# Splitting expert 0's row gather in two around the store of the last chunk, with new warm-up matmul counts on the tensor engine

A Trainium2 kernel in raw Bass, reviewed for correctness before it was run.

## The reference

~~~python
import numpy as np
import jax
import jax.numpy as jnp
def _softmax(x, axis=-1):
    return jax.nn.softmax(x, axis=axis)
def _gelu(x):
    return jax.nn.gelu(x, approximate=True)
def _silu(x):
    return jax.nn.silu(x)
def _sigmoid(x):
    return jax.nn.sigmoid(x)
def _layernorm(x, axis=-1, eps=1e-05):
    m = jnp.mean(x, axis=axis, keepdims=True)
    v = jnp.var(x, axis=axis, keepdims=True)
    return (x - m) / jnp.sqrt(v + eps)
def _scatter_add(tgt, idx, src, axis=0):
    return tgt.at[idx].add(src)
def _segment_sum(src, seg, n):
    return jax.ops.segment_sum(src, seg, n)
kernel_name = 'mk_adaln_ffn_d1_seqx_r2_eb3615'
def setup_inputs(seed: int=0):
    np.random.seed(seed)
    _w = jnp.asarray
    def _rec_inputs():
        import jax
        import jax.numpy as jnp
        _rk = jax.random.key(seed)
        x = -0.0003929 + 0.9999 * jax.random.normal(jax.random.fold_in(_rk, 1), (4, 1024, 512), jnp.float32)
        _lenS = 1024 - jax.random.randint(jax.random.fold_in(_rk, 7), (4,), 0, max(1, 1024 // 4) + 1, jnp.int32)
        _lenS2 = 1024 - jax.random.randint(jax.random.fold_in(_rk, 8), (4,), 0, max(1, 1024 // 4) + 1, jnp.int32)
        itok_B_0_63 = jax.random.randint(jax.random.fold_in(_rk, 11), (4,), 0, 64, jnp.int32)
        return (x, itok_B_0_63)
    x, itok_B_0_63 = _rec_inputs()
    def _L0_cond_setup():
        import jax, jax.numpy as jnp
        import numpy as np
        NUM_CATEGORIES = 64
        INPUT_DIM = 512
        HIDDEN_DIM = 512
        B = 128
        S = 64
        key = jax.random.key(seed)
        kx, kc, kw = jax.random.split(key, 3)
        x = jax.random.normal(kx, (B, S, INPUT_DIM), dtype=jnp.float32)
        cat_ids = jax.random.randint(kc, (B,), 0, NUM_CATEGORIES, dtype=jnp.int32)
        W = 0.02 * jax.random.normal(kw, (NUM_CATEGORIES, INPUT_DIM, HIDDEN_DIM), dtype=jnp.float32)
        b = jnp.zeros((NUM_CATEGORIES, HIDDEN_DIM), dtype=jnp.float32)
        return {'x': x, 'cat_ids': cat_ids, 'W': W, 'b': b}
    _L0_cond_all = _L0_cond_setup()
    _L0_cond_in = {k: v for k, v in _L0_cond_all.items() if k in ('W', 'b')}
    del _L0_cond_all
    def _L0_ffn_setup():
        import math
        import jax, jax.numpy as jnp
        import numpy as np
        B, S, D, F, E = (8, 1024, 512, 2048, 8)
        CAPACITY_FACTOR = 1.0
        key = jax.random.key(seed)
        k1, k2, k3, k4 = jax.random.split(key, 4)
        x = jax.random.normal(k1, (B, S, D), dtype=jnp.float32)
        Wr = jax.random.normal(k2, (D, E), dtype=jnp.float32) * (1.0 / math.sqrt(D))
        W1 = jax.random.normal(k3, (E, D, F), dtype=jnp.float32) * (1.0 / math.sqrt(D))
        W2 = jax.random.normal(k4, (E, F, D), dtype=jnp.float32) * (1.0 / math.sqrt(F))
        return {'x': x, 'Wr': Wr, 'W1': W1, 'W2': W2}
    _L0_ffn_all = _L0_ffn_setup()
    _L0_ffn_in = {k: v for k, v in _L0_ffn_all.items() if k in ('Wr', 'W1', 'W2')}
    del _L0_ffn_all
    return {'x': x, 'itok_B_0_63': itok_B_0_63, 'L0_cond_W': _L0_cond_in['W'], 'L0_cond_b': _L0_cond_in['b'], 'L0_ffn_Wr': _L0_ffn_in['Wr'], 'L0_ffn_W1': _L0_ffn_in['W1'], 'L0_ffn_W2': _L0_ffn_in['W2']}
def reference(x, itok_B_0_63, L0_cond_W, L0_cond_b, L0_ffn_Wr, L0_ffn_W1, L0_ffn_W2):
    import jax
    import jax.numpy as jnp
    def _L0_cond_ref(x, cat_ids, W, b):
        import jax, jax.numpy as jnp
        import numpy as np
        NUM_CATEGORIES = 64
        INPUT_DIM = 512
        HIDDEN_DIM = 512
        B = 128
        S = 64
        selected_W = W[cat_ids]
        selected_b = b[cat_ids]
        out = jnp.einsum('bsd,bdh->bsh', x, selected_W) + selected_b[:, None, :]
        return out
    def _L0_ffn_ref(x, Wr, W1, W2):
        import math
        import jax, jax.numpy as jnp
        import numpy as np
        B, S, D, F, E = (8, 1024, 512, 2048, 8)
        CAPACITY_FACTOR = 1.0
        b, s, d = x.shape
        t = b * s
        cap = max(math.ceil(t * CAPACITY_FACTOR / E), 1)
        xf = x.reshape(t, d)
        probs = jax.nn.softmax(xf.astype(jnp.float32) @ Wr, axis=-1)
        eidx = jnp.argmax(probs, axis=-1)
        p_tok = jnp.take_along_axis(probs, eidx[:, None], axis=1)[:, 0]
        onehot = jax.nn.one_hot(eidx, E, dtype=jnp.int32)
        rank_all = jnp.cumsum(onehot, axis=0) - onehot
        rank = jnp.take_along_axis(rank_all, eidx[:, None], axis=1)[:, 0]
        keep = rank < cap
        slot = jnp.where(keep, rank, cap)
        dispatch = jnp.zeros((E, cap + 1), dtype=jnp.int32).at[eidx, slot].set(jnp.arange(t, dtype=jnp.int32))
        valid = jnp.zeros((E, cap + 1), dtype=bool).at[eidx, slot].set(keep)
        dispatch = dispatch[:, :cap]
        valid = valid[:, :cap]
        xe = xf[dispatch]
        h = jnp.maximum(jnp.einsum('ecd,edf->ecf', xe, W1), 0.0)
        ye = jnp.einsum('ecf,efd->ecd', h, W2)
        pe = p_tok[dispatch]
        ye = ye * (pe * valid.astype(ye.dtype))[:, :, None]
        y = jnp.zeros((t, d), dtype=x.dtype).at[dispatch.reshape(-1)].add(ye.reshape(E * cap, d).astype(x.dtype))
        return y.reshape(b, s, d)
    x = x + _L0_ffn_ref(_L0_cond_ref(x, itok_B_0_63, L0_cond_W, L0_cond_b), L0_ffn_Wr, L0_ffn_W1, L0_ffn_W2)
    return x
_drawn_inputs = setup_inputs
def setup_inputs(seed=0):
    import zlib
    import numpy as np
    out = dict(_drawn_inputs(seed))
    spreads = {'L0_cond_b': (0.0, 0.1)}
    factors = {}
    for name, (base, spread) in spreads.items():
        noise = np.random.default_rng([zlib.crc32(name.encode()), seed]).standard_normal(out[name].shape)
        drawn = base * np.exp(spread * noise) if base else spread * noise
        out[name] = jnp.asarray(drawn.astype(out[name].dtype))
    for name, factor in factors.items():
        out[name] = (out[name] * factor).astype(out[name].dtype)
    return out
~~~

## The kernel before

This version passed the check below.

Parts that the change does not touch are left out, as marked.

~~~python
import concourse.bass as bass
from concourse import mybir
from contextlib import ExitStack
def moe_kernel(nc, x, x_t, cat, cond_w, cond_wt, cond_b, cond_br, w_r, w_1, w_2, out, h_rows):
    f32, f32r = mybir.dt.float32, mybir.dt.float32r
    bf16, f16, u32 = mybir.dt.bfloat16, mybir.dt.float16, mybir.dt.uint32
    ALU = mybir.AluOpType
    ACTF = mybir.ActivationFunctionType
    AX = mybir.AxisListType
    P = 128
    TOKENS, D = x.shape
    E = w_r.shape[1]
    F = w_1.shape[2]
    CATS = cond_w.shape[0]
    BATCH = cat.shape[1]
    CAP = TOKENS // E
    DK = D // P
    CH = 512
    TPC = CH // P
    NCH = TOKENS // CH
    NT = TOKENS // P
    CPB = NCH // BATCH
    SB = CAP // P
    FT = F // P
    QF = CH // P
    QN = F // CH
    HB = 2 * QF
    HI, LO = 0, 1
    TPB = TPC * CPB
    G = 32
    M_TURN = [4, 9, 14, 19]
    M_SUM = [5, 10, 15, 20]
    ROUTE = [6, 7, 11, 12, 16, 17, 21, 22]
    CHOOSE = [8, 13, 18, 23]
    PLACE = [9, 14, 19, 25]
    FILL = [11, 16, 21, 27]
    SPLIT_X = [None, None, (3, 4), (6, 7), (10, 11), (15, 16), (20, 21), (22, 24)]
    SPLIT_W = [None, (4, 4, 5, 5), (10, 11, 12, 12), (16, 17, 17, 20)]
    KEEP_FIRST, KEEP_GATHER, KEEP_BLOCK = 14, 20, 2
    SPLIT_W1 = [NT - 8, NT - 5]
    TURN = {2 * QF - 1: (0, 1), 3 * QF - 1: (2, 3)}
    Q = 6
    SKIP = 2 * TOKENS
    G = 32
    NG = CAP // G
    NQ = P // G
    ctx = ExitStack()
    with ctx:
        def sb(name, shape, dt):
            return ctx.enter_context(nc.sbuf_tensor(name, shape, dt))
        def sem(name):
            return ctx.enter_context(nc.semaphore(name))
        stage = sb("stage", [P, 4, DK, CH], f32)
        with nc.sbuf_tensor("x_more", [P, 2, DK, CH], f32) as x_more:
            pass
        w1s = [sb(f"w1_split{n}", [P, 2, DK, CH], f32r) for n in (1, 0)][::-1]
        w2s = sb("w2_split", [P, 2, 2, DK, CH], f32r)
        xts = sb("xt_split", [P, 4, 2, DK, CH], f32r)
        x_in = [stage[:, 2, :, :], stage[:, 3, :, :], x_more[:, 0, :, :], x_more[:, 1, :, :]]
        hts = xts[:, 2:4, :, :, :].rearrange("p c a (h r) n -> p (c a h) r n", r=2)
        rows = sb("rows", [P, 2, TPC, D], f32)
        b_rows = sb("b_rows", [P, BATCH, D], f32)
        select = sb("select", [P, TPB, CAP], bf16)
        logits_t = sb("logits_t", [P, CPB, P], f32)
        m_rows = sb("m_rows", [P, P], f32)
        ident = sb("ident", [P, P], f32)
        iota_c = sb("iota_c", [P, CAP], f16)
        before = sb("before", [P, P], bf16)
        ones = sb("ones", [P, P], bf16)
        wr32 = sb("wr32", [P, DK, G], f32)
        m32 = sb("m32", [P, 2, DK, G], f32)
        b_col = sb("b_col", [P, BATCH, DK], f32)
        cat_sb = sb("cat_sb", [1, BATCH], mybir.dt.int32)
        bias_g = sb("bias_g", [P, BATCH], f32)
        zeros = sb("zeros", [P, CH], bf16)
        first_e = sb("first_e", [P, TPB, E], f32)
        top = sb("top", [P, TPB], f32)
        diff = sb("diff", [P, TPB, E], f32)
        score = sb("score", [P, TPB, E], f32)
        best = sb("best", [P, TPB], f32)
        onehot = sb("onehot", [P, TPB, E], bf16)
        count = sb("count", [P, 2, E], bf16)
        added = sb("added", [P, E], f32)
        expo = sb("expo", [P, TPB, E], f32)
        total = sb("total", [P, TPB], f32)
        prob = sb("prob", [P, TPB], f32)
        rest = sb("rest", [P, TPB], f32)
        payload = sb("payload", [P, NT, Q], bf16)
        packed = sb("packed", [P, TPB, E, Q], bf16)
        ranks = sb("ranks", [P, TPB, E], f32)
        place_all = sb("place_all", [P, NT], f32)
        drop_f = sb("drop_f", [P, NT], f32)
        drop_all = sb("drop_all", [P, NT], u32)
        table = sb("table", [P, SB, E, Q], f32)
        tok_f = sb("tok_f", [P, E, SB], f32)
        hole = sb("hole", [P, E, SB], f32)
        tok_all = sb("tok_all", [P, E, SB], u32)
        put_all = sb("put_all", [P, E, SB], u32)
        p_low = sb("p_low", [P, E, SB], f32)
        part = sb("part", [P, 1], f32)
        spread_w = sb("spread_w", [P, NQ, NQ, G], f32)
        idx_all = sb("idx_all", [P, E, NG], u32)
        p_all = sb("p_all", [P, E, SB], f32)
        p_cur = sb("p_cur", [P, SB], f32)
        y_ps = ctx.enter_context(nc.psum_tensor("y_ps", [P, SB, D], f32))
        acc_ps = ctx.enter_context(nc.psum_tensor("acc_ps", [P, 2, CH], f32))
        tp_ps = ctx.enter_context(nc.psum_tensor("tp_ps", [P, 2, CH], f32))
        cond_ps = [acc_ps[:, 0, :], acc_ps[:, 1, :], tp_ps[:, 1, :]]
        def cond_bank(n):
            return y_ps[:, 3, :] if n == TPC - 1 else cond_ps[n if n < TPC else (n - TPC) % 3]
        table_ps = y_ps[:, 0, 0:SB * E * Q].rearrange("p (s n) -> p s n", s=SB)
        turned_ps = y_ps[:, 1, 0:CPB * P].rearrange("p (c n) -> p c n", c=CPB)
        tok_ps = y_ps[:, 1, 0:CPB * P].rearrange("p (t g) -> p t g", t=TPB)[:, :, 0:E]
        rank_ps = y_ps[:, 2, 0:TPB * E]
        idx_ps = y_ps[:, 1, 0:NQ * E * SB].rearrange("p (q e s) -> p q e s", q=NQ, e=E)
        m_ps = y_ps[:, 3, 0:P]
        bias_ps = y_ps[:, 3, P:P + BATCH]
        turn_ps = tp_ps[:, 0, 0:P]
        s_cat = sem("cat_loaded")
        s_const = sem("small_loaded")
        s_wr0 = sem("wr_zeroed")
        s_brow = [sem(f"bias_rows{b}_loaded") for b in range(BATCH)]
        s_x0 = [sem(f"first_xt_block{k}") for k in range(DK)]
        s_w0 = [sem(f"first_cond_block{k}") for k in range(DK)]
        s_stage = [sem(f"stage{n}_full") for n in range(4)]
        s_xin = [s_stage[2], s_stage[3], sem("xt_in2_full"), sem("xt_in3_full")]
        s_mask = sem("masks_made")
# ... lines 128 to 166 left out
        s_y = sem("y_ps_read")
        s_hg = [sem(f"h_gathered{n}") for n in range(SB)]
        s_rows = sem("h_rows_here")
        s_xg = sem("x_gathered")
        s_put = sem("scattered")
        A_LOADS = [BATCH, BATCH - 1, 1, 2]
        w1_v = w_1.rearrange("e (k p) f -> p e k f", p=P)
        w2_v = w_2.rearrange("e (q k p) d -> p (e q) k d", p=P, k=DK)
        xt_v = x_t.rearrange("(k p) n -> p k n", p=P)
        h_parts = h_rows.rearrange("n (a d) -> (n a) d", a=NQ)
        h_quart = rows[:, 0, :, :].rearrange("p t d -> p (t d)")
        x_v = x.rearrange("(e t p) d -> p e t d", p=P, t=BATCH)
        h_v = h_rows.rearrange("(c t p) d -> p c t d", p=P, t=TPC)
        block = ctx.enter_context(nc.Block(no_gpsimd_drain=True))
        @block.sync
        def _(sp):
            def load_w1(e, q, slot):
                sp.dma_start(stage[:, slot, :, :],
                             w1_v[:, bass.ds(e, 1), :, q * CH:(q + 1) * CH].rearrange("p o k f -> p (o k) f")
                             ).then_inc(s_stage[slot], 16)
            def load_w2(n, slot):
                sp.dma_start(stage[:, 2 + slot, :, :],
                             w2_v[:, bass.ds(n, 1), :, :].rearrange("p o k d -> p (o k) d")
                             ).then_inc(s_stage[2 + slot], 16)
            sp.dma_start(cat_sb[0:1, :], cat).then_inc(s_cat, 16)
# ... lines 192 to 195 left out
            def cond_view(b):
                return cond_w[bass.ds(cats[b], 1), :, :].rearrange("o (k p) h -> p (o k) h", p=P)
            for k in range(DK):
                if k >= DK // 2:
                    sp.dma_start(stage[:, 2, k, :], xt_v[:, k, 0:CH]).then_inc(s_x0[k], 16)
                sp.dma_start(stage[:, 1, k, :], cond_view(0)[:, k, :]).then_inc(s_w0[k], 16)
            def load_cond_wt(b):
                sp.dma_start(stage[:, 0, :, :], cond_wt[bass.ds(cats[b], 1), :, :].rearrange(
                    "o (p k) d -> p (o k) d", p=P)).then_inc(s_stage[0], 16)
            def load_xt(c):
                sp.dma_start(x_in[c % 4], xt_v[:, :, c * CH:(c + 1) * CH]).then_inc(s_xin[c % 4], 16)
            def load_bias_rows(b):
                sp.dma_start(b_rows[:, b, :], cond_br[bass.ds(cats[b], 1), :].to_broadcast([P, D])
                             ).then_inc(s_brow[b], 16)
            load_xt(1)
# ... lines 211 to 215 left out
            for b in range(BATCH):
                sp.dma_start(b_col[:, b, :], cond_b[bass.ds(cats[b], 1), :].rearrange("o (p k) -> p (o k)", p=P)
                             ).then_inc(s_const, 16)
            def load_next_xt(c):
# ... lines 220 to 237 left out
            load_cond_wt(2)
            load_next_xt(6)
            load_next_xt(7)
            load_cond(3)
            sp.wait_ge(s_turn, 3)
            load_cond_wt(3)
            sp.wait_ge(s_xlo, DK + 2 * (NCH - 4))
            sp.wait_ge(s_lt, NCH - 3)
            load_w2(0, 0)
            sp.wait_ge(s_turn, BATCH)
            load_w1(0, 0, 0)
            sp.wait_ge(s_wlo, DK * BATCH)
            load_w1(0, 1, 1)
            sp.wait_ge(s_xlo, DK + 2 * (NCH - 3))
            sp.wait_ge(s_lt, NCH - 2)
            load_w2(1, 1)
            for t in range(TPC):
                sp.wait_ge(s_accf, TPC * (NCH - 1) + t + 1)
                sp.dma_start(h_v[:, NCH - 1, t, :], rows[:, (NCH - 1) % 2, t, :]).then_inc(s_hlast, 16)
            def load_x_rows(e):
                sp.dma_start(b_rows[:, :, :], x_v[:, bass.ds(e, 1), :, :].rearrange("p o t d -> p (o t) d")
                             ).then_inc(s_xrow, 16)
            def load_later(e, q):
                later = q + 2
                sp.wait_ge(s_w1lo, e * (2 * QN) + 2 * (q + 1))
                load_w1(e + later // QN, later % QN, q % 2)
                sp.wait_ge(s_w2lo, e * (2 * QN) + 2 * (q + 1))
                load_w2(e * QN + later, q % 2)
            for s in range(SB):
                sp.wait_ge(s_hg[s], 16)
            with sp.Fori(0, E - 1) as e:
                for q in range(QN):
                    load_later(e, q)
                    if q == 1:
                        sp.wait_ge(s_xfree, e + 1)
                        load_x_rows(e)
            for q in range(QN - 2):
                load_later(E - 1, q)
            sp.wait_ge(s_xfree, E)
            load_x_rows(E - 1)
            sp.wait_ge(s_w1lo, 2 * (E * QN - 1))
            sp.sem_inc(s_stage[0], 16)
        @block.gpsimd
        def _(pool):
            nc.gpsimd.memset(ones[:, :], 1.0).then_inc(s_mask, 1)
            nc.gpsimd.memset(zeros[:, :], 0.0).then_inc(s_mask, 1)
            nc.gpsimd.memset(wr32[:, :, :], 0.0).then_inc(s_wr0, 1)
            nc.gpsimd.memset(m32[:, :, :, :], 0.0).then_inc(s_wr0, 1)
            nc.gpsimd.memset(ident[:, :], 0.0).then_inc(s_mask, 1)
            nc.gpsimd.memset(before[:, :], 1.0).then_inc(s_mask, 1)
            nc.gpsimd.memset(payload[:, :, :], 1.0).then_inc(s_mask, 1)
            nc.gpsimd.memset(count[:, 0, :], 0.0).then_inc(s_mask, 1)
            pool.wait_ge(s_mask, 6)
            nc.gpsimd.affine_select(out=ident[:, :], in_=ident[:, :], compare_op=ALU.not_equal, fill=1.0,
                                    base=0, pattern=[[-1, P]], channel_multiplier=1).then_inc(s_mask, 1)
            nc.gpsimd.affine_select(out=before[:, :], in_=before[:, :], compare_op=ALU.is_gt, fill=0.0,
                                    base=0, pattern=[[1, P]], channel_multiplier=-1).then_inc(s_mask, 1)
            nc.gpsimd.iota(iota_c[:, :], pattern=[[1, CAP]], base=0, channel_multiplier=0,
                           allow_small_or_imprecise_dtypes=True).then_inc(s_mask, 1)
            nc.gpsimd.iota(first_e[:, :, :], pattern=[[0, TPB], [-1, E]], base=E, channel_multiplier=0,
                           allow_small_or_imprecise_dtypes=True).then_inc(s_mask, 1)
            nc.gpsimd.iota(payload[:, :, 0], pattern=[[1, NT]], base=0, channel_multiplier=0,
                           allow_small_or_imprecise_dtypes=True).then_inc(s_mask, 1)
            nc.gpsimd.iota(payload[:, :, 1], pattern=[[0, NT]], base=0, channel_multiplier=1,
                           allow_small_or_imprecise_dtypes=True).then_inc(s_mask, 1)
            pool.wait_ge(s_mask, 12)
            nc.gpsimd.tensor_copy(spread_w[:, :, :, :], ident[:, :].rearrange("p (q g) -> p q g", q=NQ)
                                  .unsqueeze(2).to_broadcast([P, NQ, NQ, G])).then_inc(s_mask, 1)
            for c in range(NCH - 1):
                pool.wait_ge(s_accf, TPC * (c + 1))
                pool.dma_start(h_v[:, c, :, :], rows[:, c % 2, :, :]).then_inc(s_hst[c % 2], 16)
            def gather(which, source, e, done):
                for s in range(SB):
                    pool.indirect_dma_start(
                        out=rows[:, which, s, :], out_offset=None, in_=source,
                        in_offset=bass.IndirectOffsetOnAxis(ap=tok_all[:, e, s:s + 1], axis=0),
                        bounds_check=TOKENS - 1, oob_is_err=False).then_inc(done[s], 16)
            def gather_quarters(e):
                for t in range(NG):
                    pool.indirect_dma_start(
                        out=h_quart[:, t * P:(t + 1) * P], out_offset=None, in_=h_parts,
                        in_offset=bass.IndirectOffsetOnAxis(ap=idx_all[:, e, t:t + 1], axis=0),
                        bounds_check=NQ * TOKENS - 1, oob_is_err=False).then_inc(s_hq, 16)
            pool.wait_ge(s_idx, 1)
            pool.wait_ge(s_hst[0], 16 * (NCH // 2))
            pool.wait_ge(s_hst[1], 16 * (NCH // 2 - 1))
            pool.wait_ge(s_hlast, 16 * TPC)
            pool.sem_inc(s_xfree, 1)
            gather(0, h_rows, 0, s_hg)
            pool.wait_ge(s_tp, DK)
            pool.wait_ge(s_quart, 1)
            gather_quarters(1)
            gather(1, x, 0, [s_xg] * SB)
            for e in range(E):
                pool.wait_ge(s_hq, 16 * NG * min(e + 1, E - 1))
                pool.sem_inc(s_rows, 1)
                if e + 2 < E:
                    pool.wait_ge(s_tp, DK * (e + 2))
                    gather_quarters(e + 2)
                pool.wait_ge(s_xrow, 16 * (e + 1))
                for t in range(BATCH):
                    pool.indirect_dma_start(
                        out=out, out_offset=bass.IndirectOffsetOnAxis(ap=drop_all[:, BATCH * e + t:BATCH * e + t + 1],
                                                                      axis=0),
                        in_=b_rows[:, t, :], in_offset=None,
                        bounds_check=TOKENS - 1, oob_is_err=False).then_inc(s_drop, 16)
                for s in range(SB):
                    pool.wait_ge(s_y, SB * e + s + 2)
                    pool.indirect_dma_start(
                        out=out, out_offset=bass.IndirectOffsetOnAxis(ap=put_all[:, e, s:s + 1], axis=0),
                        in_=rows[:, 1, s, :], in_offset=None,
                        bounds_check=TOKENS - 1, oob_is_err=False).then_inc(s_put, 16)
                pool.wait_ge(s_put, 16 * SB * (e + 1))
                pool.wait_ge(s_drop, 16 * BATCH * (e + 1))
                pool.sem_inc(s_xfree, 1)
                if e + 1 < E:
                    gather(1, x, e + 1, [s_xg] * SB)
        @block.scalar
        def _(act):
# ... lines 357 to 366 left out
            def split_cond(b, k):
                if b == 0:
                    act.wait_ge(s_w0[k], 16)
                else:
                    act.wait_ge(s_stage[1], 16 * b)
                if b >= 2:
# ... lines 373 to 398 left out
            for k in range(DK // 2):
                act.dma_start(stage[:, 2, k, :], xt_v[:, k, 0:CH]).then_inc(s_x0[k], 16)
            for k, w in ((0, None), (1, 0), (2, 1), (3, 2), (None, 3)):
                if k is not None:
                    split_first(k)
                if w is not None:
                    split_cond(0, w)
            for h in range(2):
                split_xt(1, h)
            for n in range(NT):
                if n in M_TURN:
                    copy_turned(M_TURN.index(n))
                if n in ROUTE:
                    copy_logits(ROUTE.index(n))
                if n in CHOOSE:
                    exps(CHOOSE.index(n))
                for c in range(2, NCH):
                    for h in range(2):
# ... lines 417 to 422 left out
                if n in SPLIT_W1:
                    split_w1(SPLIT_W1.index(n), 16 * (A_LOADS[0] + 1), 0)
            def split_xe(n, par, k, bank):
                act.wait_ge(s_tp, n + 1)
# ... lines 427 to 429 left out
            with act.Fori(0, E // 2) as pair:
                for par in range(2):
                    for j in range(FT):
# ... lines 433 to 437 left out
                        if m < 2:
                            slot = (q + 1) % 2
                            split_w1(m, pair * (16 * QN) + 16 * ((par * QN + q + 1) // 2 + 1 + A_LOADS[slot]), slot)
                        else:
                            slot = q % 2
                            split_w2(m - 2, pair * (16 * QN) + 16 * ((par * QN + q) // 2 + 1 + A_LOADS[2 + slot]), slot)
# ... lines 444 to 447 left out
        def _(dve):
            chained = [0]
            def then(ins):
                chained[0] += 1
                ins.then_inc(s_dve, 1)
# ... lines 453 to 473 left out
            def store_h(c, t):
# ... lines 475 to 478 left out
                if n % (TPC * CPB) == 0:
                    dve.wait_ge(s_brow[c // CPB], 16)
                nc.vector.tensor_tensor(rows[:, c % 2, t, :], cond_bank(n), b_rows[:, c // CPB, :],
                                        ALU.add).then_inc(s_accf, 1)
            def wide(v):
                return v.unsqueeze(2).to_broadcast([P, TPB, E])
            def choose(b):
                dve.wait_ge(s_lg, b + 1)
                then(nc.vector.tensor_reduce(top[:, :], tok_ps, AX.X, ALU.max))
                if b >= 1:
                    dve.wait_ge(s_exp, b)
# ... lines 490 to 493 left out
                dve.wait_ge(s_diff, b + 1)
                then(nc.vector.scalar_tensor_tensor(score[:, :, :], diff[:, :, :], 0.0, first_e[:, :, :],
                                                    ALU.is_equal, ALU.mult))
                then(nc.vector.tensor_reduce(best[:, :], score[:, :, :], AX.X, ALU.max))
                if b >= 1:
                    dve.wait_ge(s_rank, b)
                then(nc.vector.tensor_tensor(onehot[:, :, :], score[:, :, :], wide(best[:, :]), ALU.is_equal))
                then(nc.vector.tensor_reduce(added[:, :], onehot[:, :, :].rearrange("p t e -> p e t"),
                                             AX.X, ALU.add))
                nc.vector.tensor_tensor(count[:, 1 - b % 2, :], count[:, b % 2, :], added[:, :], ALU.add
                                        ).then_inc(s_oh, 1)
            def place(b):
                tiles = slice(TPB * b, TPB * (b + 1))
                dve.wait_ge(s_exp, b + 1)
                then(nc.vector.tensor_reduce(total[:, :], expo[:, :, :], AX.X, ALU.add))
                then(nc.vector.reciprocal(prob[:, :], total[:, :]))
                then(nc.vector.tensor_copy(payload[:, tiles, 3], prob[:, :]))
                then(nc.vector.tensor_tensor(rest[:, :], prob[:, :], payload[:, tiles, 3], ALU.subtract))
                then(nc.vector.tensor_copy(payload[:, tiles, 4], rest[:, :]))
                then(nc.vector.tensor_tensor(payload[:, tiles, 5], rest[:, :], payload[:, tiles, 4], ALU.subtract))
                if b >= 1:
                    dve.wait_ge(s_tab, b)
                nc.vector.tensor_tensor(packed[:, :, :, :],
                                        onehot[:, :, :].unsqueeze(3).to_broadcast([P, TPB, E, Q]),
                                        payload[:, tiles, :].unsqueeze(2).to_broadcast([P, TPB, E, Q]),
                                        ALU.mult)
                dve.wait_ge(s_rank, b + 1)
                then(nc.vector.tensor_tensor(ranks[:, :, :], rank_ps.rearrange("p (t e) -> p t e", t=TPB),
                                             onehot[:, :, :], ALU.mult))
                then(nc.vector.tensor_reduce(place_all[:, tiles], ranks[:, :, :], AX.X, ALU.add))
                for t in range(TPB):
                    last = nc.vector.tensor_scalar(select[:, t, :], iota_c[:, :], place_all[:, TPB * b + t:TPB * b + t + 1], None,
                                                   ALU.is_equal)
                last.then_inc(s_sel, 1)
            def split_w1(half, count, slot):
                dve.wait_ge(s_w1hi, count)
                ks = slice(2 * half, 2 * half + 2)
                nc.vector.tensor_tensor(w1s[slot][:, LO, ks, :], stage[:, slot, ks, :],
                                        w1s[slot][:, HI, ks, :].bitcast(f32), ALU.subtract).then_inc(s_w1lo, 1)
            def split_w2(half, count, slot):
                dve.wait_ge(s_w2hi, count)
                ks = slice(2 * half, 2 * half + 2)
                nc.vector.tensor_tensor(w2s[:, slot, LO, ks, :], stage[:, 2 + slot, ks, :],
                                        w2s[:, slot, HI, ks, :].bitcast(f32), ALU.subtract).then_inc(s_w2lo, 1)
            def make_tables():
                by_e = "p s e -> p e s"
                dve.wait_ge(s_tab, BATCH)
                then(nc.vector.tensor_copy(table[:, :, :, :].rearrange("p s e q -> p s (e q)"),
                                           table_ps))
                then(nc.vector.scalar_tensor_tensor(tok_f[:, :, :], table[:, :, :, 0].rearrange(by_e), float(P),
                                                    table[:, :, :, 1].rearrange(by_e), ALU.mult, ALU.add))
                then(nc.vector.tensor_copy(tok_all[:, :, :], tok_f[:, :, :]))
                then(nc.vector.scalar_tensor_tensor(drop_f[:, :], payload[:, :, 0], float(P), payload[:, :, 1],
                                                    ALU.mult, ALU.add))
                then(nc.vector.tensor_scalar(place_all[:, :], place_all[:, :], float(CAP), float(SKIP),
                                             ALU.is_lt, ALU.mult))
                then(nc.vector.tensor_tensor(drop_f[:, :], drop_f[:, :], place_all[:, :], ALU.add))
                then(nc.vector.tensor_copy(drop_all[:, :], drop_f[:, :]))
                then(nc.vector.tensor_scalar(hole[:, :, :], table[:, :, :, 2].rearrange(by_e), -float(SKIP),
                                             float(SKIP), ALU.mult, ALU.add))
                then(nc.vector.tensor_tensor(put_all[:, :, :], tok_f[:, :, :], hole[:, :, :], ALU.add))
                then(nc.vector.tensor_tensor(p_low[:, :, :], table[:, :, :, 4].rearrange(by_e),
                                             table[:, :, :, 5].rearrange(by_e), ALU.add))
                nc.vector.tensor_tensor(p_all[:, :, :], table[:, :, :, 3].rearrange(by_e), p_low[:, :, :],
                                        ALU.add).then_inc(s_idx, 1)
            for a in range(NQ):
                last = nc.vector.memset(part[a * G:(a + 1) * G, :], float(a))
            then(last)
            dve.wait_ge(s_mask, 13)
            for k, w in ((0, None), (1, 0), (2, 1), (3, 2), (None, 3)):
                if k is not None:
                    split_first(k)
                if w is not None:
                    split_cond(0, w)
            for h in range(2):
                split_xt(1, h)
            for n in range(NT):
                store_h(n // TPC, n % TPC)
                if n in M_SUM:
                    copy_m(M_SUM.index(n))
                if n in CHOOSE:
                    choose(CHOOSE.index(n))
                if n in PLACE:
                    place(PLACE.index(n))
                for c in range(2, NCH):
                    for h in range(2):
# ... lines 580 to 585 left out
                if n in SPLIT_W1:
                    split_w1(SPLIT_W1.index(n), SPLIT_W1.index(n) + 1, 0)
                if n == FILL[-1] + 1:
                    make_tables()
# ... lines 590 to 593 left out
            dve.wait_ge(s_spread, 1)
            nc.vector.tensor_scalar(idx_all[:, :, :].rearrange("p e (s q) -> p q e s", q=NQ), idx_ps, float(NQ),
                                    part[:, 0:1], ALU.mult, ALU.add).then_inc(s_quart, 1)
            for k in range(DK):
                split_xe(k, 0, k, y_ps[:, k, :])
# ... lines 599 to 604 left out
            with dve.Fori(0, E // 2) as pair:
                for par in range(2):
                    e = pair * 2 + par
                    for j in range(FT):
# ... lines 609 to 615 left out
                        if m < 2:
                            split_w1(m, halves + m + 3, (q + 1) % 2)
                        else:
                            split_w2(m - 2, halves + m - 1, q % 2)
                        if j in TURN:
# ... lines 621 to 626 left out
                    dve.wait_ge(s_y, e * SB + 1)
                    nc.vector.tensor_copy(p_cur[:, :], p_all[:, bass.ds(e, 1), :].rearrange("p o s -> p (o s)")
                                          ).then_inc(s_pcur, 1)
                    dve.wait_ge(s_pcur, e + 1)
                    dve.wait_ge(s_xg, e * 64 + 64)
                    for s in range(SB):
                        dve.wait_ge(s_f2, e * SB + s + 1)
                        nc.vector.scalar_tensor_tensor(rows[:, 1, s, :], y_ps[:, s, :], p_cur[:, s:s + 1],
                                                       rows[:, 1, s, :], ALU.mult, ALU.add).then_inc(s_y, 1)
        @block.tensor
        def _(pe):
            PARTS = ((HI, HI), (HI, LO), (LO, HI))
            def m_turn(b):
                pe.wait_ge(s_stage[0], 16 * (b + 1))
                if b == 0:
                    pe.wait_ge(s_const, 16 * (BATCH + 1))
                    pe.wait_ge(s_wr0, 2)
                    pe.wait_ge(s_accf, TPC)
                else:
                    pe.wait_ge(s_ltc, CPB * b)
                    pe.wait_ge(s_mcopy, b)
# ... lines 648 to 679 left out
            def rank_of(b):
# ... lines 681 to 683 left out
                nc.tensor.matmul(rank_ps, before[:, :], onehot[:, :, :].rearrange("p t e -> p (t e)"),
                                 start=True, stop=False)
                for t in range(TPB - 1):
                    later = TPB - 1 - t
                    nc.tensor.matmul(rank_ps[:, (t + 1) * E:], ones[:, :],
                                     onehot[:, t:t + 1, :].to_broadcast([P, later, E]),
                                     start=False, stop=False)
                nc.tensor.matmul(rank_ps, ones[:, :],
                                 count[:, b % 2, :].unsqueeze(1).to_broadcast([P, TPB, E]),
                                 start=False, stop=True).then_inc(s_rank, 1)
            def fill_table(b):
                pe.wait_ge(s_sel, b + 1)
                for t in range(TPB):
                    for s in range(SB):
                        last = nc.tensor.matmul(table_ps[:, s, :], select[:, t, s * P:(s + 1) * P],
                                                packed[:, t, :, :].rearrange("p e q -> p (e q)"),
                                                start=False, stop=(b, t, s) == (BATCH - 1, TPB - 1, SB - 1))
                last.then_inc(s_tab, 1)
            def open_table():
                nc.tensor.matmul(table_ps.rearrange("p s n -> p (s n)"), ones[:, :], zeros[:, 0:SB * E * Q],
                                 start=True, stop=False)
            def first_tiles():
                for k in range(DK):
                    for a, w in PARTS:
# ... lines 708 to 710 left out
                        elif w == LO:
                            pe.wait_ge(s_wlo, k + 1)
                        else:
                            pe.wait_ge(s_xlo, k + 1)
                        if k == DK - 1:
                            continue
                        for t in range(TPC):
                            nc.tensor.matmul(cond_bank(t), xts[:, 0, a, k, t * P:(t + 1) * P], w2s[:, 0, w, k, :],
                                             start=(k == 0 and (a, w) == (HI, HI)), stop=False)
                for t in range(TPC):
                    for a, w in PARTS:
                        last = nc.tensor.matmul(cond_bank(t), xts[:, 0, a, DK - 1, t * P:(t + 1) * P],
                                                w2s[:, 0, w, DK - 1, :], start=False, stop=(a, w) == (LO, HI))
                    last.then_inc(s_acc, 1)
            def cond_tile(c, t):
                n = TPC * c + t
                if t == 0:
                    pe.wait_ge(s_xlo, DK + 2 * c)
                    pe.wait_ge(s_wlo, DK * (c // CPB + 1))
                pe.wait_ge(s_accf, n - 3 if n < TPC + 3 else n - 2)
                for k in range(DK):
                    for a, w in PARTS:
# ... lines 733 to 736 left out
                last.then_inc(s_acc, 1)
            def keep_warm(times):
                for _ in range(times):
                    nc.tensor.matmul(acc_ps[:, 1, :], ones[:, :], zeros[:, :], start=True, stop=True)
            pe.wait_ge(s_mask, 2)
            keep_warm(KEEP_FIRST)
            first_tiles()
            pe.wait_ge(s_mask, 13)
            open_table()
            for n in range(TPC, NT):
                cond_tile(n // TPC, n % TPC)
                if n in FILL:
                    fill_table(FILL.index(n))
                if n in M_TURN:
                    m_turn(M_TURN.index(n))
                if n in M_SUM:
                    m_sum(M_SUM.index(n))
                if n in ROUTE:
                    route(ROUTE.index(n))
                if n in CHOOSE:
                    by_token(CHOOSE.index(n))
                if n in PLACE:
                    rank_of(PLACE.index(n))
            def transpose_block(bank, s, k):
                return nc.tensor.transpose(bank[:, s * P:(s + 1) * P], rows[:, 0, s, :].rearrange(
                    "p (r b) -> p b r", b=DK)[:, k, :], ident[:, :])
            def spread(q):
                return nc.tensor.matmul(idx_ps[:, q, :, :].rearrange("p e s -> p (e s)"),
                                        spread_w[:, q, :, :].rearrange("p a g -> p (a g)"),
                                        tok_f[:, :, :].rearrange("p e s -> p (e s)"), start=True, stop=True)
            pe.wait_ge(s_idx, 1)
            for q in range(NQ):
                last = spread(q)
            last.then_inc(s_spread, 1)
            pe.wait_ge(s_accf, NT)
            keep_warm(KEEP_GATHER)
            pe.wait_ge(s_quart, 1)
            for s in range(SB):
                pe.wait_ge(s_hg[s], 16)
                for k in range(DK):
                    last = transpose_block(y_ps[:, k, :], s, k)
                    if s == SB - 1:
                        last.then_inc(s_tp, 1)
                if s < SB - 1:
                    keep_warm(KEEP_BLOCK)
            with pe.Fori(0, E // 2) as pair:
                for par in range(2):
                    def second(q):
                        pe.wait_ge(s_w2lo, pair * (4 * QN) + 2 * (par * QN + q + 1))
                        if q == 0:
                            pe.wait_ge(s_y, pair * (2 * SB) + par * SB + 1)
                        pe.wait_ge(s_accf, NT + pair * (2 * FT) + par * FT + QF * (q + 1))
                        for s in range(SB):
                            for jj in range(QF):
                                j = q * QF + jj
                                for a, w in PARTS:
                                    last = nc.tensor.matmul(y_ps[:, s, :], hts[:, j % HB, a, s * P:(s + 1) * P],
                                                            w2s[:, q % 2, w, jj, :],
                                                            start=(j == 0 and (a, w) == (HI, HI)),
                                                            stop=(j == FT - 1 and (a, w) == (LO, HI)))
                            if q == QN - 1:
                                last.then_inc(s_f2, 1)
                    for j in range(FT):
                        slot, jj = (j // QF) % 2, j % QF
                        tile = pair * (2 * FT) + par * FT + j
                        if jj == 0:
                            pe.wait_ge(s_w1lo, pair * (4 * QN) + 2 * (par * QN + j // QF + 1))
                        pe.wait_ge(s_accf, NT - 1 + tile)
                        for k in range(DK):
                            if j == 0:
                                pe.wait_ge(s_xelo, pair * (2 * DK) + par * DK + k + 1)
                            for w, a in PARTS:
                                last = nc.tensor.matmul(acc_ps[:, j % 2, :], w1s[slot][:, w, k, jj * P:(jj + 1) * P],
                                                        xts[:, par, a, k, :],
# ... lines 811 to 816 left out
def kernel(**inputs):
# ... lines 818 to 837 left out
    }
    nc = bacc.Bacc("TRN2", target_bir_lowering=False, num_devices=1)
    args = [nc.dram_tensor(n, a.shape, mybir.dt.from_np(a.dtype), kind="ExternalInput").ap()
            for n, a in arrays.items()]
    out = nc.dram_tensor("out", x.shape, mybir.dt.float32, kind="ExternalOutput").ap()
    h_rows = nc.dram_tensor("h_rows", x.shape, mybir.dt.float32).ap()
    moe_kernel(nc, *args, out, h_rows)
    r = run_bass_kernel_spmd(nc, [arrays], core_ids=[0])
    return r.results[0]["out"].reshape(batch, seq, width)
~~~

## The change

The gather of expert 0's rows from `h_rows` used to wait until the last chunk of 512 tokens had been stored. Now a first pass over `tok_all[:, 0, :]` fetches every row below `TOKENS - CH` while that chunk is still being computed, using the bounds check to skip later rows. After `s_hlast`, a second pass over `tok_late` fetches only the skipped rows. The filler matmul counts are adjusted, and `KEEP_SPLIT` keeps the tensor engine busy while the first tokens are being split.

~~~diff
--- before.py
+++ after.py
@@ -35,9 +35,9 @@
     PLACE = [9, 14, 19, 25]
     FILL = [11, 16, 21, 27]
     SPLIT_X = [None, None, (3, 4), (6, 7), (10, 11), (15, 16), (20, 21), (22, 24)]
     SPLIT_W = [None, (4, 4, 5, 5), (10, 11, 12, 12), (16, 17, 17, 20)]
-    KEEP_FIRST, KEEP_GATHER, KEEP_BLOCK = 14, 20, 2
+    KEEP_FIRST, KEEP_GATHER, KEEP_BLOCK, KEEP_SPLIT = 14, 25, 3, 5
     SPLIT_W1 = [NT - 8, NT - 5]
     TURN = {2 * QF - 1: (0, 1), 3 * QF - 1: (2, 3)}
     Q = 6
     SKIP = 2 * TOKENS
@@ -94,8 +94,10 @@
         table = sb("table", [P, SB, E, Q], f32)
         tok_f = sb("tok_f", [P, E, SB], f32)
         hole = sb("hole", [P, E, SB], f32)
         tok_all = sb("tok_all", [P, E, SB], u32)
+        tok_late = sb("tok_late", [P, SB], u32)
+        late_f = sb("late_f", [P, SB], f32)
         put_all = sb("put_all", [P, E, SB], u32)
         p_low = sb("p_low", [P, E, SB], f32)
         part = sb("part", [P, 1], f32)
         spread_w = sb("spread_w", [P, NQ, NQ, G], f32)
@@ -263,9 +265,9 @@
                 load_w1(e + later // QN, later % QN, q % 2)
                 sp.wait_ge(s_w2lo, e * (2 * QN) + 2 * (q + 1))
                 load_w2(e * QN + later, q % 2)
             for s in range(SB):
-                sp.wait_ge(s_hg[s], 16)
+                sp.wait_ge(s_hg[s], 32)
             with sp.Fori(0, E - 1) as e:
                 for q in range(QN):
                     load_later(e, q)
                     if q == 1:
@@ -320,11 +322,18 @@
                         bounds_check=NQ * TOKENS - 1, oob_is_err=False).then_inc(s_hq, 16)
             pool.wait_ge(s_idx, 1)
             pool.wait_ge(s_hst[0], 16 * (NCH // 2))
             pool.wait_ge(s_hst[1], 16 * (NCH // 2 - 1))
+            def gather_first(index, tokens):
+                for s in range(SB):
+                    pool.indirect_dma_start(
+                        out=rows[:, 0, s, :], out_offset=None, in_=h_rows,
+                        in_offset=bass.IndirectOffsetOnAxis(ap=index[:, s:s + 1], axis=0),
+                        bounds_check=tokens - 1, oob_is_err=False).then_inc(s_hg[s], 16)
+            gather_first(tok_all[:, 0, :], TOKENS - CH)
             pool.wait_ge(s_hlast, 16 * TPC)
+            gather_first(tok_late, TOKENS)
             pool.sem_inc(s_xfree, 1)
-            gather(0, h_rows, 0, s_hg)
             pool.wait_ge(s_tp, DK)
             pool.wait_ge(s_quart, 1)
             gather_quarters(1)
             gather(1, x, 0, [s_xg] * SB)
@@ -542,8 +551,11 @@
                                            table_ps))
                 then(nc.vector.scalar_tensor_tensor(tok_f[:, :, :], table[:, :, :, 0].rearrange(by_e), float(P),
                                                     table[:, :, :, 1].rearrange(by_e), ALU.mult, ALU.add))
                 then(nc.vector.tensor_copy(tok_all[:, :, :], tok_f[:, :, :]))
+                then(nc.vector.tensor_scalar(late_f[:, :], tok_f[:, 0, :], float(TOKENS - CH), float(SKIP),
+                                             ALU.is_lt, ALU.mult))
+                then(nc.vector.tensor_tensor(tok_late[:, :], tok_f[:, 0, :], late_f[:, :], ALU.add))
                 then(nc.vector.scalar_tensor_tensor(drop_f[:, :], payload[:, :, 0], float(P), payload[:, :, 1],
                                                     ALU.mult, ALU.add))
                 then(nc.vector.tensor_scalar(place_all[:, :], place_all[:, :], float(CAP), float(SKIP),
                                              ALU.is_lt, ALU.mult))
@@ -771,15 +783,14 @@
             pe.wait_ge(s_accf, NT)
             keep_warm(KEEP_GATHER)
             pe.wait_ge(s_quart, 1)
             for s in range(SB):
-                pe.wait_ge(s_hg[s], 16)
+                pe.wait_ge(s_hg[s], 32)
                 for k in range(DK):
                     last = transpose_block(y_ps[:, k, :], s, k)
                     if s == SB - 1:
                         last.then_inc(s_tp, 1)
-                if s < SB - 1:
-                    keep_warm(KEEP_BLOCK)
+                keep_warm(KEEP_BLOCK if s < SB - 1 else KEEP_SPLIT)
             with pe.Fori(0, E // 2) as pair:
                 for par in range(2):
                     def second(q):
                         pe.wait_ge(s_w2lo, pair * (4 * QN) + 2 * (par * QN + q + 1))
~~~

## The check

The check is the build for the chip, then a run in the instruction-level simulator with its race detector on. The run must end, and the outputs must be finite and agree with the reference within bounds. The ways it can end:

A. it passes
B. a data race: two accesses to the same memory (SBUF, PSUM or DRAM) that nothing orders, a PSUM bank conflict among them
C. a semaphore race: a wait that different increments can meet, or an increment or clear that is not ordered with a wait and can change what the wait sees
D. deadlock or hang: instructions wait on each other for ever, whether the build finds the cycle, the simulator stops, or the run times out
E. NaN or inf turns up in an output or on the way
F. wrong values: finite, but they differ from the reference by more than the check allows
G. a read of memory that was never written or still holds another tile's data, or an access out of bounds
H. the build refuses the kernel: no space, an operand or instruction that the hardware rules do not allow, or a check of the builder such as low-precision accumulation
I. the chip stops the program with an error

## The review, before the run

Sizes: TOKENS 4096, CH 512, NCH 8, TPC 4, SB 4, E 8, SKIP 8192.

**`h_rows` in DRAM: early gather against the last store.** Pool waits for `s_hst[0]` at 64 (chunks 0, 2, 4, 6) and `s_hst[1]` at 48 (chunks 1, 3, 5), so rows 0..3583 have landed. Sync may still be writing chunk 7, rows 3584..4095, through `h_v[:, NCH - 1, t, :]`. The early pass has `bounds_check=tokens - 1`, which is 3583, so it never fetches a row of chunk 7. By bytes there is no conflict. However, `in_=h_rows` names the whole tensor, so a detector that charges an indirect read with its whole source would report a race.

**`rows[:, 0, s, :]`: two gathers into one destination.** Nothing makes the second pass wait for the first, since `s_hlast` counts only sync's stores. The Trainium skill's DMA page says that two DMAs on one queue are not ordered, so safety rests on disjoint rows.
- For tok < 3584, `late_f` is 8192, so `tok_late` is at least 8192. It fails the check against 4095 and is skipped in the second pass.
- For tok >= 3584, `late_f` is 0. The row is skipped in the first pass and fetched in the second.
- An empty slot has token 0 and is fetched once, early.

Each partition is therefore written exactly once. This requires a skipped gather row to leave its destination alone. The scatters to `out` already rely on skipping, but a skipped row on a gather is new here.

The old kernel offers partial evidence. Within one expert, four `drop_all` and four `put_all` scatters write `out` with no wait between them for an earlier one's completion, and that passed. Either the detector uses the rows actually touched, or it orders DMAs of one queue. The second explanation would not cover sync's store against Pool's early read.

**Earlier users of `rows[:, 0]`.** Chunk 6 is its last user, and that store is covered by `s_hst[0]` at 64. Chunk 7 uses `rows[:, 1]`. The leftover contents are finite.

**Semaphores.** Each `s_hg[s]` receives 16 + 16. Both shown waits, on sync and on the tensor engine, ask for 32, which only both completions can supply. No shown wait remains at 16. `s_xfree` still gets its first increment after `s_hlast`, so `b_rows` is no longer being read when x rows are loaded.

**Indices.** `late_f` and `tok_late` are both issued under `then`, and the last table operation increments `s_idx`, which Pool waits for. `tok_f` is an exact integer in fp32. The tensor_scalar form matches the `place_all` line, and the f32 sum written to u32 matches `put_all`. `index[:, s:s + 1]` gives [P, 1] for both an AP and a tensor handle.

**Deadlock.** `make_tables` runs at n = 28 on the vector engine and does not depend on the gather. Sync stores chunk 7 before its `s_hg` wait. No cycle appears.

**PSUM.** The extra `keep_warm` writes `acc_ps[:, 1, :]` after `s_accf` has reached NT. The split reads `y_ps` banks. The tensor engine's tile j = 1 later reopens that bank with its own start, in program order, so no reader overlaps.

**Space.** The two tensors add 16 bytes per partition each. My count of the visible allocations is about 205 KiB against roughly 208 KiB usable, so they fit.

**Numerics.** The gathered values are unchanged, and the warm-up products are never read.

The place that deserves least trust is the early gather: its read of `h_rows` beside sync's store, and its write of `rows[:, 0]` unordered with the late pass. Both are disjoint by data, and both are unsafe if whole access patterns are charged.

Chances: A 0.57, B 0.32, C 0.02, D 0.01, E 0.01, F 0.04, G 0.01, H 0.02, I 0.00.

Forecast: A.

## The result

The version failed with a data race.

~~~text
RaceCondition: Single-core race (core 0)
WRITE(rows) without proper synchronization with prior op WRITE(rows) that updates h_gathered0 to 16, but this WRITE only waited on h_gathered0 >= 0. Both are SDMA packets (numbered per (queue, engine) ring, over the whole run, in the order their producers registered them): prior is packets on SWDGE queue 0 (qPoolDynamic) engines 0,1,2,3,4,5,6,7,8,9,10,11,12,13,14,15 (#7 on engine 0); current is packets on SWDGE queue 0 (qPoolDynamic) engines 0,1,2,3,4,5,6,7,8,9,10,11,12,13,14,15 (#11 on engine 0): same ring (engine 0), but no packet from #7 up to (not including) #11 carries DMB or WB, and a bi [cut]
Prior Instruction I-337 :  PL DMACopy out=[dt.float32@rows_set:[[4096, 128], [1, 512]]] in=[dt.float32@h_rows_set:[[512, 4096], [1, 512]], dt.uint32@tok_all_set:[[32, 128], [1, 1]], R[Pool_val_3583_335]] queue=qPoolDynamic mode=Copy oob_is_err=False cce_op=AluOpType.bypass single_packet=False ant_dge_precooked=False  update:S[h_gathered0]+=16
Current Instruction I-350 :  PL DMACopy out=[dt.float32@rows_set:[[4096, 128], [1, 512]]] in=[dt.float32@h_rows_set:[[512, 4096], [1, 512]], dt.uint32@tok_late_set:[[4, 128], [1, 1]], R[Pool_val_4095_348]] queue=qPoolDynamic mode=Copy oob_is_err=False cce_op=AluOpType.bypass single_packet=False ant_dge_precooked=False  update:S[h_gathered0]+=16
~~~

## The repair

A later version passed the same check. Against the failing version:

~~~diff
--- before.py
+++ after.py
@@ -320,23 +320,25 @@
                         out=h_quart[:, t * P:(t + 1) * P], out_offset=None, in_=h_parts,
                         in_offset=bass.IndirectOffsetOnAxis(ap=idx_all[:, e, t:t + 1], axis=0),
                         bounds_check=NQ * TOKENS - 1, oob_is_err=False).then_inc(s_hq, 16)
             pool.wait_ge(s_idx, 1)
             pool.wait_ge(s_hst[0], 16 * (NCH // 2))
             pool.wait_ge(s_hst[1], 16 * (NCH // 2 - 1))
             def gather_first(index, tokens):
                 for s in range(SB):
                     pool.indirect_dma_start(
-                        out=rows[:, 0, s, :], out_offset=None, in_=h_rows,
+                        out=rows[:, 0, s, :], out_offset=None, in_=h_rows[0:tokens, :],
                         in_offset=bass.IndirectOffsetOnAxis(ap=index[:, s:s + 1], axis=0),
                         bounds_check=tokens - 1, oob_is_err=False).then_inc(s_hg[s], 16)
             gather_first(tok_all[:, 0, :], TOKENS - CH)
             pool.wait_ge(s_hlast, 16 * TPC)
+            for s in range(SB):
+                pool.wait_ge(s_hg[s], 16)
             gather_first(tok_late, TOKENS)
             pool.sem_inc(s_xfree, 1)
             pool.wait_ge(s_tp, DK)
             pool.wait_ge(s_quart, 1)
             gather_quarters(1)
             gather(1, x, 0, [s_xg] * SB)
             for e in range(E):
                 pool.wait_ge(s_hq, 16 * NG * min(e + 1, E - 1))
                 pool.sem_inc(s_rows, 1)
~~~

## Which parts matter

Each of these was run through the same check:

- only the part of the repair at lines 329 to 329 (from `out=rows[:, 0, s, :], out_offset=None, in_=h_rows,`) of the failing version: failed with a data race, as before
- only the part of the repair at lines 334 to 334 (from `gather_first(tok_late, TOKENS)`) of the failing version: passed the check

## Why

The fault is in these two calls and the wait between them:

`gather_first(tok_all[:, 0, :], TOKENS - CH)`
`pool.wait_ge(s_hlast, 16 * TPC)`
`gather_first(tok_late, TOKENS)`

Both calls write `out=rows[:, 0, s, :]` with `out_offset=None`. The destination is a plain access pattern: all 128 partitions and 512 columns of `rows` for each `s`. Only the source row is indirect. For each `s`, two DMAs therefore name the same destination.

The single wait between them is on `s_hlast`. Sync's four stores of the last chunk raise it, so it says nothing about whether Pool's first gathers have landed. The first increment of `s_hg[s]` is the completion signal of the first pass, and Pool never waits for it before issuing the second.

The message says exactly this. The prior op is a gather through `tok_all_set` with bound 3583, "that updates h_gathered0 to 16". The current one goes through `tok_late_set` with bound 4095 and "only waited on h_gathered0 >= 0", which is no wait. Both instructions print the same pattern on `rows_set`.

The packet numbers agree with one packet per DMA on engine 0 of Pool's queue. The seven chunk stores of `for c in range(NCH - 1)` take #0 to #6 and the four first-pass gathers take #7 to #10. The first late gather is then #11. The pair reported is `s` = 0 against `s` = 0; the other three pairs have the same form.

The shared ring does not help: "no packet from #7 up to (not including) #11 carries DMB or WB". The Trainium skill's page "DMA: Bandwidth & Descriptors" says the same of writes: when a later descriptor completes, an earlier one on the same queue need not have finished writing.

By data the two passes are disjoint. A token below 3584 gets `late_f` = 8192 and fails the second bound. A later token fails the first bound. The detector still objected, although the skip splits the partitions between the passes.

The part that removes the failure is the added loop:

`for s in range(SB):`
`    pool.wait_ge(s_hg[s], 16)`

Alone it passed. At that point only the first pass has incremented `s_hg[s]`, so 16 can only mean that this pass has landed. Every second-pass write is then ordered after it. This is real ordering, not merely a change of what is declared. The waits at 32 on sync and on the tensor engine stay correct.

`in_=h_rows[0:tokens, :]` is not part of the cure. Alone it failed as before, and the wait passed without it. It narrows the source that the early pass declares, but leaves the two writes to `rows` unordered. The run with only the wait also shows that the early read of the whole `h_rows` beside sync's last stores was not reported.

The filler counts, the table arithmetic and the change from 16 to 32 were untouched by the repair and passed with it.

The evidence does not settle why the unordered scatters to `out` pass. One explanation is that the detector follows the rows an indirect side really touches, while it charges a plain side in full. The message is also cut off before its end.

## On a chip

Probably only the checker objects: by the code's arithmetic each partition is fetched by exactly one pass, and the readers wait for 32, so order between the passes would not change the bytes. This rests on a skipped row writing nothing to its destination, which no page or run here shows for the chip. If a skipped row did write, the bytes would depend on the order, and the Trainium skill's "DMA: Bandwidth & Descriptors" gives none between two DMAs of one queue. The added wait would not make them right then, because the second pass would write over rows that the first had fetched.

## The review in hindsight

The review named the cause but chose another letter. It wrote "Nothing makes the second pass wait for the first, since `s_hlast` counts only sync's stores", listed the write of `rows[:, 0]` as a place of least trust, and gave B 0.32.

The step that went wrong is the "partial evidence" from the `drop_all` and `put_all` scatters: "Either the detector uses the rows actually touched, or it orders DMAs of one queue." Those scatters have an indirect destination, `out_offset=bass.IndirectOffsetOnAxis(...)`. The new gathers have `out_offset=None`, so their destination is a fixed pattern, identical in both passes. A pass on the first form was taken as evidence for the second. Comparing the two `out_offset` arguments would have shown before any run that the precedent had another form and need not apply.

The queue-order explanation also sat badly with the page the review had itself cited, and the message rejects it for these two gathers.

The first concern the review listed was the read of `h_rows`. The run with only the wait passed with that read unchanged, so it was not what failed.

The arithmetic on `late_f`, the bounds, the 16 + 16 counts and the table ordering was right. The part run with only the wait passed with all of that unchanged.

## What to carry to other kernels

When one DMA is split into two that name the same plain destination, wait for the first one's completion semaphore before issuing the second, even if bounds checks make the rows disjoint and both use one queue. Read which side of an indirect DMA is plain: here two gathers with the same plain destination were reported as a race, although each partition was meant for only one of them. A wait on another engine's stores that do not themselves depend on the first DMA, such as `s_hlast` here, does not order the second DMA after the first.
